# A change to a kernel

A Trainium2 kernel in raw Bass. Each change is traced through the code before it is run; then its result is given, and at the end why.

## The inputs

From the reference program:

~~~python
kernel_name = 'mk_vit_tower_d1_tok_img768_r4_a4e7ed'
~~~

The reference program's inputs, by name, type and shape:

~~~text
x: float32 [16, 3, 64, 64]
L0_tok_W0: float32 [64, 48]
L0_tok_b0: float32 [64]
L0_tok_W1: float32 [64, 192]
L0_tok_b1: float32 [64]
L0_tok_W2: float32 [64, 768]
L0_tok_b2: float32 [64]
L0_tok_Wf: float32 [192, 192]
L0_tok_bf: float32 [192]
L0_tok_idx0: int32 [4096]
L0_tok_idx1: int32 [1024]
L0_tok_idx2: int32 [256]
L0_attn_w_qkv: float32 [192, 576]
L0_attn_w_out: float32 [192, 192]
L0_attn_b_out: float32 [192]
L0_attn_ln_g: float32 [192]
L0_attn_ln_b: float32 [192]
L0_ffn_Wr: float32 [16, 192]
L0_ffn_W1: float32 [16, 192, 768]
L0_ffn_b1: float32 [16, 768]
L0_ffn_W2: float32 [16, 768, 192]
L0_ffn_b2: float32 [16, 192]
~~~

## The kernel

This version passes the check below. Parts that the changes do not touch are left out, as marked.

~~~python
import concourse.bass as bass
from concourse import mybir
from contextlib import ExitStack
def vit_tower(nc, x0, x1, x2, w0t, w1t, w2t, b012, wft, bf, idx0, idx1, idx2, w_qkv, w_out, b_out, ln_g, ln_b,
              wrt, ew1, eb1, ew2, eb2, c_ident, c_tri, c_interp1, c_interp2, c_iota, out):
    fp32, bf16, i32, u32 = mybir.dt.float32, mybir.dt.bfloat16, mybir.dt.int32, mybir.dt.uint32
    ALU, ACT, AX = mybir.AluOpType, mybir.ActivationFunctionType, mybir.AxisListType
    ds = bass.ds
    P = 128
    B, T, E = out.shape
    TT = T // P
    NT = B * TT
# ... lines 13 to 33 left out
    NE, _, FF = ew1.shape
# ... lines 35 to 46 left out
    SEG = P + NT * P
    RW, PR = E + 16, 16
    OFF = 2 * NT * P + P + 2 * P * PR
    EPS = 1e-5
    SCALE = 1.0 / HD ** 0.5
    slot_d = nc.dram_tensor("slot_rows", (NE * SEG + P * PR, RW), fp32).ap()
# ... lines 53 to 63 left out
    with ctx:
# ... lines 65 to 146 left out
        pad_i = early([P, 2, PR], i32)
# ... lines 148 to 151 left out
        N_X2 = B // B2 * (2 * X2 + E) + 2 * TOPK * TT + 2 * PR
# ... lines 153 to 173 left out
        padt2 = under_qs([P, PR, RW])
# ... lines 175 to 178 left out
        on = sb("on", [P, TT, HEADS, HD])
# ... lines 180 to 193 left out
        padt = sb("padt", [P, PR, RW])
# ... lines 195 to 263 left out
        S, ST, M0, M1 = BK[:, 0:HU, :], BK[:, HU:2 * HU, :], BK[:, 6, :], BK[:, 7, :]
# ... lines 265 to 274 left out
        names = ("ld_const ld_fold ld_idx0 ld_idx1 ld_idx2 ga0 ga1 ga2 dve_init pool_init act_xs "
# ... lines 276 to 278 left out
                 "act_yb dve_st2 dve_mv2 dve_yn dve_st3 dve_mv3 dve_x2 dve_lg dve_pick dve_ls dve_cnt dve_pr dve_adr act_ex pe_rk act_xc dve_ln pool_vid st_id0 st_id1 pool_rs1 pool_rs2 pool_rs3 "
# ... lines 280 to 310 left out
        def moe_loads(sp):
# ... lines 312 to 314 left out
            def rows(t):
                at = sp.value_load(rowi[0:1, t:t + 1], min_val=0, max_val=NE * SEG + P * PR - P)
# ... lines 317 to 320 left out
                sp.dma_start(xt[t % NB][:, :], slot_d[ds(at, P), :]).then_inc(s[f"m_x{t % NB}"], 16)
# ... lines 322 to 450 left out
        def early_rows(act, t):
            at = act.value_load(rowi[0:1, t:t + 1], min_val=0, max_val=NE * SEG + P * PR - P)
            act.wait_ge(s["m_xT"], t - NB + 1)
            nc.scalar.dma_start(xt[t % NB][:, :], slot_d[ds(at, P), :]).then_inc(s[f"m_x{t % NB}"], 16)
# ... lines 455 to 537 left out
        def early_entries(dve):
            V = nc.vector
            V.tensor_scalar(seen_g[:, :], seen_i[:, PAD:], float(-P), float(SEG), ALU.mult, ALU.add)
# ... lines 541 to 565 left out
        def table_places(dve):
# ... lines 567 to 580 left out
            V.scalar_tensor_tensor(r_x4[:, 3:4], r_e[:, :], float(SEG), r_t[:, :], ALU.mult, ALU.add)
# ... lines 582 to 651 left out
        def t_fetch(pool, t):
# ... lines 653 to 657 left out
            at = pool.value_load(rowi[0:1, t:t + 1], min_val=0, max_val=NE * SEG + P * PR - P)
            nc.gpsimd.dma_start(xt[t % NB][:, :], slot_d[ds(at, P), :]).then_inc(s[f"m_f{t % NB}"], 16)
# ... lines 660 to 758 left out
        def _(pe):
# ... lines 760 to 1129 left out
            pe.wait_ge(s["dve_init"], 4)
# ... lines 1131 to 1133 left out
        def _(act):
# ... lines 1135 to 1191 left out
            def a_exp(i, u, src=ST):
                if isinstance(i, int) and U * i + TURN.index(u) == 0:
                    act.wait_ge(s["st_id1"], 16)
# ... lines 1195 to 1320 left out
        def _(dve):
            nc.vector.memset(ones[:, :], 1.0).then_inc(s["dve_init"], 1)
# ... lines 1323 to 1326 left out
            nc.vector.memset(tot[:, NE:NE + 1], float(B * SEG))
            nc.vector.memset(ones16[:, :], 1.0).then_inc(s["dve_init"], 1)
            dve.wait_ge(s["dve_init"], 2)
# ... lines 1330 to 1333 left out
            nc.vector.memset(padt[:, :, :], 0.0)
            nc.vector.memset(padt2[:, :, :], 0.0)
            for p in range(2):
                last = nc.vector.memset(xr[p][:, :, :, :], 0.0)
            last.then_inc(s["dve_init"], 1)
            dve.wait_ge(s["dve_init"], 3)
# ... lines 1340 to 1342 left out
            nc.vector.tensor_copy(ident16[:, :], ident[:, :]).then_inc(s["dve_init"], 1)
# ... lines 1344 to 1353 left out
            nc.vector.tensor_copy(padt[:, :, E], pad_i[:, 0, :])
            last = nc.vector.tensor_copy(padt2[:, :, E], pad_i[:, 1, :])
            last.then_inc(s["dve_init"], 1)
            def lanes():
# ... lines 1358 to 1364 left out
                dve.wait_ge(s["dve_init"], 5)
# ... lines 1366 to 1498 left out
            def b_adr(j, p):
# ... lines 1500 to 1508 left out
                nc.vector.scalar_tensor_tensor(adr[p][:, :, :], ix[:, :, 0:TOPK].rearrange("p t k -> p k t"), float(SEG),
# ... lines 1510 to 1607 left out
                b_stats(k)
                b_adr(l, l % 2)
                b_x2(k)
                b_yst(j)
                t_biased(dve, 0)
                b_yn(j)
                ln_own(j)
                t_biased(dve, 1)
                b_stats_own(j)
                t_across(dve, 4)
                b_lg(k)
                b_top(k, raw(k))
                b_x2(j)
                t_biased(dve, 2)
                b_hot(k)
                b_count(k, k % 2)
                t_across(dve, 5)
                b_adr(k, k % 2)
                t_biased(dve, 3)
                t_across(dve, 6)
                b_lg(j)
                b_top(j, raw(j))
                t_biased(dve, 4)
                b_hot(j)
                b_count(j, j % 2)
                t_across(dve, 7)
                t_biased(dve, 5)
                t_across(dve, 8)
                early_taken(dve)
                table_ends(dve)
                b_adr(j, j % 2)
                t_biased(dve, 6)
                t_across(dve, 9)
                table_places(dve)
                t_biased(dve, 7)
                t_across(dve, 10)
                t_biased(dve, 8)
                t_across(dve, 11)
                table_lists(dve)
                t_biased(dve, 9)
                t_across(dve, 12)
                for t in range(10, NEARLY - 2):
                    t_biased(dve, t)
                    t_across(dve, t + 3)
            over_images(dve, step, -4, 2, 4, drain)
            moe_vector(dve)
        @block.gpsimd
        def _(pool):
            nc.gpsimd.memset(mhalf[:, :], -0.5)
            nc.gpsimd.memset(epsc[:, :], EPS).then_inc(s["pool_init"], 1)
            nc.gpsimd.iota(pid_i[:, :], [[1, 1]], base=0, channel_multiplier=1).then_inc(s["pool_init"], 1)
            for p in range(2):
                for k in range(TOPK):
                    last = nc.gpsimd.iota(vid_i[:, p, k, :], [[1, TT]], base=k * FIRST + TT * (p - 2),
                                          channel_multiplier=NT)
            last.then_inc(s["pool_init"], 1)
            for p in range(2):
                last = nc.gpsimd.iota(pad_i[:, p, :], [[1, PR]], base=FIRST + NTOK + p * P * PR, channel_multiplier=PR)
            last.then_inc(s["pool_init"], 1)
            nc.gpsimd.iota(place_i[:, :], [[1, NEARLY // 3], [NEARLY // 3, 3]], base=0, channel_multiplier=0) \
                .then_inc(s["pool_init"], 1)
            nc.gpsimd.memset(cum[:, :, :, :], 1.0).then_inc(s["pool_init"], 1)
            pool.wait_ge(s["ld_idx2"], 16)
            for c in range(T2 * GP // P):
                nc.gpsimd.indirect_dma_start(g2[:, c, :], None, x2,
                                             bass.IndirectOffsetOnAxis(i2[:, c:c + 1], 0)).then_inc(s["ga2"], 16)
            pool.wait_ge(s["ld_idx1"], 16)
            for c in range(T1 * GP // P):
                nc.gpsimd.indirect_dma_start(g1r[:, c, :], None, x1,
                                             bass.IndirectOffsetOnAxis(i1[:, c:c + 1], 0)).then_inc(s["ga1"], 16)
            pool.wait_ge(s["ld_idx0"], 16)
            for c in range(TT):
                for g in range(GP):
                    at = c * GP + g
                    if at == 9:
                        pool.wait_ge(s["act_wf"], 2)
                        pool.wait_ge(s["dve_wf"], 1)
                    if at == 12:
                        pool.wait_ge(s["act_x2T_"], 1)
                    if at == 17:
# ... lines 1688 to 1693 stand in the diff
                        pool.wait_ge(s["ld_o2"], 32)
# ... lines 1695 to 1706 stand in the diff
                nc.gpsimd.tensor_tensor(var[:, :], mv[:, :, 1], epsc[:, :], ALU.add).then_inc(added, 1)
                pool.wait_ge(added, n + 1)
                nc.gpsimd.tensor_tensor(rs[:, :], var[:, :], mhalf[:, :], ALU.pow).then_inc(done, 1)
            def f_qk3(n, which, ready, done):
                pool.wait_ge(ready, n + 1)
                c = STAGE[which]
                nc.gpsimd.tensor_tensor(qk[:, 2, c, :], qkr[:, c, :], qk[:, 1, c, :], ALU.subtract).then_inc(done, 1)
            def a_nm(i, v):
                pool.wait_ge(s["dve_max"], U * i + 2 * v + 2)
                wait_prev(pool, s["pe_nmT"], 2 * i)
                m, rest, at = negmax[:, :, v * HH:(v + 1) * HH], nmr[:, v, :, :], NPART * (2 * i + v)
                one = ones[:, 0:TT * HH].rearrange("p (t h) -> p t h", t=TT)
                nc.gpsimd.tensor_tensor(nm[:, v, :, 0, :], m, one, ALU.mult).then_inc(s["pool_nmp"], 1)
                pool.wait_ge(s["pool_nmp"], at + 1)
                nc.gpsimd.tensor_tensor(rest, m, nm[:, v, :, 0, :], ALU.subtract).then_inc(s["pool_nmp"], 1)
                pool.wait_ge(s["pool_nmp"], at + 2)
                nc.gpsimd.tensor_tensor(nm[:, v, :, 1, :], rest, one, ALU.mult).then_inc(s["pool_nmp"], 1)
                pool.wait_ge(s["pool_nmp"], at + 3)
                nc.gpsimd.tensor_tensor(nm[:, v, :, 2, :], rest, nm[:, v, :, 1, :], ALU.subtract) \
                    .then_inc(s["pool_nm"], 1)
            def ln(j):
                hj = hr[:, ds(TT * j, TT), :]
                pool.wait_ge(s["dve_yn"], j + 1)
                nc.gpsimd.tensor_tensor(yg[:, :, :], yn[:, :, :], lng_b[:, :].unsqueeze(1).to_broadcast([P, TT, E]),
                                        ALU.mult).then_inc(s["pool_ln"], 1)
                pool.wait_ge(s["pool_ln"], 2 * j + 1)
                nc.gpsimd.tensor_tensor(yl[:, :, :], yg[:, :, :], lnb_b[:, :].unsqueeze(1).to_broadcast([P, TT, E]),
                                        ALU.add).then_inc(s["pool_ln"], 1)
                pool.wait_ge(s["pool_ln"], 2 * j + 2)
                nc.gpsimd.tensor_tensor(hj, hj, yl[:, :, :], ALU.add).then_inc(s["pool_h2"], 1)
                apart(pool)
                pool.wait_ge(s["pool_h2"], j + 1)
            def res(j):
                hj = hr[:, ds(TT * j, TT), :]
                apart(pool)
                pool.wait_ge(s["dve_x2"], j + 1)
                nc.gpsimd.tensor_tensor(hj, hj, x2c[:, :, :], ALU.add).then_inc(s["pool_r"], 1)
            def b_vid(j, p):
                pool.wait_ge(s[f"st_id{p}"], 16 * TOPK * TT * half(j, p) + 16)
                pool.wait_ge(s["dve_adr"], 2 * j + 2)
                pool.wait_ge(s["act_xc"], j + 1)
                nc.gpsimd.tensor_tensor(xr[p][:, :, :, E], xr[p][:, :, :, E], step4[:, :, :], ALU.add).then_inc(s["pool_vid"], 1)
            def b_place(j, p, k, t):
                apart(pool)
                pool.wait_ge(s["pool_vid"], j + 1)
                nc.gpsimd.indirect_dma_start(slot_d, bass.IndirectOffsetOnAxis(adr[p][:, k, t:t + 1], 0),
                                             xr[p][:, t, k, :], None).then_inc(s[f"st_id{p}"], 16)
            def step(i, p, on):
                if on(1):
                    f_qk3(i + 1, 0, s["act_q2"], s["pool_q3"])
                if on(-3):
                    rsqrt(rs3, mv3, var3, s["dve_mv3"], s["dve_x2"], s["pool_var3"], s["pool_rs3"], i - 3)
                if on(1):
                    f_qk3(i + 1, 1, s["act_k2"], s["pool_k3"])
                if on(-4):
                    b_vid(i - 4, p)
                    b_place(i - 4, p, 0, 0)
                if on(0):
                    a_nm(i, 0)
                if on(-4):
                    b_place(i - 4, p, 0, 1)
                if on(-3):
                    res(i - 3)
                if on(2):
                    rsqrt(rs1, mv1, var1, s["dve_mv1"], s["dve_x1"], s["pool_var1"], s["pool_rs1"], i + 2)
                if on(-2):
                    rsqrt(rs2, mv2, var2, s["dve_mv2"], s["dve_yn"], s["pool_var2"], s["pool_rs2"], i - 2)
                if on(0):
                    a_nm(i, 1)
                if on(-4):
                    b_place(i - 4, p, 1, 0)
                if on(-2):
                    ln(i - 2)
                if on(-4):
                    b_place(i - 4, p, 1, 1)
            def rs2_(j):
                rsqrt(rs2, mv2, var2, s["dve_mv2"], s["dve_yn"], s["pool_var2"], s["pool_rs2"], j)
            def rs3_(j):
                rsqrt(rs3, mv3, var3, s["dve_mv3"], s["dve_x2"], s["pool_var3"], s["pool_rs3"], j)
            def place(j, *at):
# ... lines 1787 to 1856 left out
    T, P = 256, 128
# ... lines 1858 to 1886 left out
~~~

## The check

Each version is built for the chip and then run in the instruction-level simulator with its race detector on. The run must end, and the outputs must be finite and agree with the reference within bounds. A version can fail by a data race, a semaphore race, a deadlock, NaN or inf, wrong values, a read of memory that it has not written, or a refusal by the build. The simulator fills memory that was never written with NaN and refuses most reads of bytes that still belong to an earlier tile.

## Change 1, to the kernel above

~~~diff
--- before.py
+++ after.py
@@ -1688,6 +1688,12 @@
                         pool.wait_ge(s["dve_g1"], 1)
                     if at == 20:
                         pool.wait_ge(s["act_x1T_"], 1)
+                    pool.wait_ge(s["dve_init"], 5)
+                    nc.gpsimd.dma_start(slot_d[0:NE * SEG, :].rearrange("(e s) c -> e s c", e=NE)[:, 0:P, :]
+                                        .rearrange("e (b r) c -> e b (r c)", r=PR),
+                                        padt[:, :, :].rearrange("p r c -> p (r c)")).then_inc(s["st_id0"], 16)
+                    nc.gpsimd.dma_start(slot_d[NE * SEG:NE * SEG + P * PR, :].rearrange("(p r) c -> p (r c)", r=PR),
+                                        padt2[:, :, :].rearrange("p r c -> p (r c)")).then_inc(s["st_id1"], 16)
                     if at == 24:
                         pool.wait_ge(s["dve_o2"], 1)
                     if at == 29:
@@ -1695,12 +1701,6 @@
                     nc.gpsimd.indirect_dma_start(g0[:, c, g, :], None, x0,
                                                  bass.IndirectOffsetOnAxis(i0[:, c, g:g + 1], 0)) \
                         .then_inc(s["ga0"], 16)
-            pool.wait_ge(s["dve_init"], 5)
-            nc.gpsimd.dma_start(slot_d[0:NE * SEG, :].rearrange("(e s) c -> e s c", e=NE)[:, 0:P, :]
-                                .rearrange("e (b r) c -> e b (r c)", r=PR),
-                                padt[:, :, :].rearrange("p r c -> p (r c)")).then_inc(s["st_id0"], 16)
-            nc.gpsimd.dma_start(slot_d[NE * SEG:NE * SEG + P * PR, :].rearrange("(p r) c -> p (r c)", r=PR),
-                                padt2[:, :, :].rearrange("p r c -> p (r c)")).then_inc(s["st_id1"], 16)
             def rsqrt(rs, mv, var, ready, free, added, done, n):
                 pool.wait_ge(ready, n + 1)
                 wait_prev(pool, free, n)
~~~

### Trace

1. The diff has two hunks, one move.
- Hunk one inserts `pool.wait_ge(s["dve_init"], 5)` and two `nc.gpsimd.dma_start` writes to `slot_d` (sources `padt`, `padt2`; semaphores `st_id0`, `st_id1`, 16 each) between `if at == 20:` and `if at == 24:`.
- Hunk two removes those same lines from after the gather loops.

2. Indentation decides how often the block runs. The inserted lines stand level with `if at == 20:` and with the gather `nc.gpsimd.indirect_dma_start(g0[:, c, g, :], ...)`. They are outside the body of `if at == 20:` and inside `for g in range(GP):`. The removed lines stood level with `for c in range(TT):`, so they ran once. The block now runs TT*GP times.

3. The count can be bounded. With `T, P = 256, 128`, TT is 2. The tests on `at` reach 29 and `at = c * GP + g`, so for that test to be met 2*GP must exceed 29, giving GP at least 15 and at least 30 trips. Trip at=0: wait, pad write to `slot_d[0:NE*SEG]`, pad write to the last `P*PR` rows, gather. Trip at=1: the same two writes again, with identical addresses. A middle trip, at=20, waits on `act_x1T_` and repeats them. The last trip does the same. `st_id0` and `st_id1` each receive at least 480 instead of 16 from padding.

4. Does the earlier wait on `dve_init` block? On trip 0 the pool queue has issued all gathers for `g2` and `g1r`, and none for `g0`. The increments 1 to 5 come from the `ones`, `ones16`, `xr`, `ident16` and `padt2` lines. The pad copy needs `pad_i`, whose iota the pool issues before the loops. The printed DVE lines before the fifth increment wait only on `dve_init`; lines 1323-1326, 1330-1333, 1340-1342 and 1344-1353 are left out. No printed line closes a cycle with `ga0`.

5. Are the operands legal and written? The access patterns are the ones of the removed lines. `padt` and `padt2` are memset and then receive `pad_i` in column E, and `dve_init` 5 is attached to the last copy. The first pair of reads therefore follows the writes. No fault arises there.

6. Are two successive pad writes ordered? Trip 0 writes `slot_d[NE * SEG:NE * SEG + P * PR, :]` and increments `st_id1`. Trip 1 writes the same bytes. Between them the pool issues one gather and waits for `dve_init` 5, already met. Nothing waits for `st_id1` 16. The Trainium skill's DMA page says that two DMAs through the same engine and queue are not ordered in their writes, and that the completion semaphore is the ordering available. This is a write-write overlap on DRAM, and the same holds for the `padt` destination. Both writes carry equal bytes, so the values would not betray it, but the accesses remain unordered.

7. What about the source buffers? `padt2 = under_qs(...)` is placed in shared storage, and `a_exp` has `act.wait_ge(s["st_id1"], 16)` before its first exponential. With one pad DMA, 16 meant that its read of `padt2` had finished. Now 16 is reached after the first of at least 30 DMAs, or by partial increments from several. The exact overlay layout is left out, but the wait no longer covers every read by its name.

8. Do the token scatters stay protected? `b_vid` waits for `16 * TOPK * TT * half(j, p) + 16`. For the first use of each parity, where `half` gives 0, that is 16, while the padding alone contributes at least 480. For later uses of the parity the offset is also satisfied by padding, so the add into `xr[p][:, :, :, E]` no longer waits for the earlier scatter that reads `xr[p]`.

9. Could the semaphore itself be reported first? The overlapping DRAM writes of step 6 are issued already at at=0 and at=1, on every schedule.

10. Ranking: the repeated, unordered pad writes to `slot_d` come first and are certain. The `st_id1` and `st_id0` thresholds that padding meets early come next, then wrong values. A deadlock has no printed support. The forecast is a failure by a data race on `slot_d`.

Verdict before the run: it fails with a data race (chance of passing: 4 in 100).

### Result

The version failed with a data race.

~~~text
RaceCondition: Single-core race (core 0)
WRITE(slot_rows) without proper synchronization with prior op WRITE(slot_rows) that updates st_id0 to 16, but this WRITE only waited on st_id0 >= 0. Both are SDMA packets (numbered per (queue, engine) ring, over the whole run, in the order their producers registered them): prior is packets on SWDGE queue 0 (qPoolDynamic) engines 0,1,2,3,4,5,6,7,8,9,10,11,12,13,14,15 (#10 on engine 0); current is packets on SWDGE queue 0 (qPoolDynamic) engines 0,1,2,3,4,5,6,7,8,9,10,11,12,13,14,15 (#13 on engine 0): same ring (engine 0), but no packet from #10 up to (not including) #13 carries DMB or WB, and a  [cut]
Prior Instruction I-13112 :  PL DMACopy wait:S[dve_init]>=5 out=[dt.float32@slot_rows_set:[[878592, 16], [3328, 8], [1, 3328]]] in=[dt.float32@padt_set:[[3328, 128], [1, 1], [1, 3328]]] queue=qPoolDynamic mode=Copy oob_is_err=True cce_op=AluOpType.bypass single_packet=False ant_dge_precooked=False  update:S[st_id0]+=16
Current Instruction I-13118 :  PL DMACopy wait:S[dve_init]>=5 out=[dt.float32@slot_rows_set:[[878592, 16], [3328, 8], [1, 3328]]] in=[dt.float32@padt_set:[[3328, 128], [1, 1], [1, 3328]]] queue=qPoolDynamic mode=Copy oob_is_err=True cce_op=AluOpType.bypass single_packet=False ant_dge_precooked=False  update:S[st_id0]+=16
~~~

## Trying a fix

Step 6 found this fault, on the count from step 2. I-13112 and I-13118 are both the `padt` write, updating `st_id0` by 16; #10 and #13 on engine 0 fit consecutive trips. The packet explanation is cut. The repair must issue both pad writes once.

~~~diff
--- before.py
+++ after.py
@@ -1689,10 +1689,10 @@
                     if at == 20:
                         pool.wait_ge(s["act_x1T_"], 1)
-                    pool.wait_ge(s["dve_init"], 5)
-                    nc.gpsimd.dma_start(slot_d[0:NE * SEG, :].rearrange("(e s) c -> e s c", e=NE)[:, 0:P, :]
-                                        .rearrange("e (b r) c -> e b (r c)", r=PR),
-                                        padt[:, :, :].rearrange("p r c -> p (r c)")).then_inc(s["st_id0"], 16)
-                    nc.gpsimd.dma_start(slot_d[NE * SEG:NE * SEG + P * PR, :].rearrange("(p r) c -> p (r c)", r=PR),
-                                        padt2[:, :, :].rearrange("p r c -> p (r c)")).then_inc(s["st_id1"], 16)
+                        pool.wait_ge(s["dve_init"], 5)
+                        nc.gpsimd.dma_start(slot_d[0:NE * SEG, :].rearrange("(e s) c -> e s c", e=NE)[:, 0:P, :]
+                                            .rearrange("e (b r) c -> e b (r c)", r=PR),
+                                            padt[:, :, :].rearrange("p r c -> p (r c)")).then_inc(s["st_id0"], 16)
+                        nc.gpsimd.dma_start(slot_d[NE * SEG:NE * SEG + P * PR, :].rearrange("(p r) c -> p (r c)", r=PR),
+                                            padt2[:, :, :].rearrange("p r c -> p (r c)")).then_inc(s["st_id1"], 16)
                     if at == 24:
                         pool.wait_ge(s["dve_o2"], 1)
~~~

Inside `if at == 20:` the block runs once, still before the last gathers. The two writes cover disjoint rows of `slot_d`, and each semaphore gets 16 from padding again, as `a_exp` and `b_vid` count it. The remaining risk is the earlier `dve_init` wait: the left-out DVE lines before its fifth increment might need a later gather. That is unlikely, since `dve_g1` was already awaited at 17 and initialisation stands first in the DVE program. Chance of passing: 93 in 100.

The patched version passed the check.

The run confirms that one issue at `at == 20` passes, including the earlier `dve_init` wait; the patched version was not run on a chip. The patch cures the fault with no added order and keeps the move ahead of the last gathers. It gives up only the repeats and an issue on the trips before 20. The unlikely dependence in the forecast was a guess at left-out DVE lines.

## Why change 1 failed

The deciding rule is in the message (same ring, no packet carrying DMB or WB) and on the Trainium skill's DMA page: one engine and queue do not order two writes, and the completion semaphore does. Before the change the block stood after both loops, so each region was written once by padding.

The reported pair writes equal bytes, so alone it would not change values. On a chip the repetition may still do harm by the route of step 8, so far as the left-out lines bear it out.

The trace in hindsight. Steps 2 and 6 decided it and hold: the indentation gives the trip count, and the count gives two unordered writes of the same bytes. Step 6 quoted the `padt2` write and named `padt` as well; the report took `padt`. The later fault in step 8 was not reached by a run of its own. Step 7 rests on the unprinted layout of `under_qs`, and step 8 on the unprinted `half`. In the patched version padding gives 16 to each semaphore again, which removes the ground of both. Step 4 left a deadlock open over omitted DVE lines; the passing run settles that for the wait at `at == 20`.

To carry over. When a one-time DMA is moved next to an `if` inside a loop, read its indentation and count its trips. A later DMA write to the same bytes must be ordered after the earlier one, for which a wait on the earlier write's completion semaphore serves, and every threshold that counted on one such increment must be recounted.
